# A change to a kernel

A Trainium2 kernel in Tile. Each change is traced through the code before it is run; then its result is given, and at the end why.

## The inputs

The reference program's inputs, by name, type and shape:

~~~text
x: float32 [8, 512, 32, 32]
L0_conv_norm_w: float32 [512]
L0_conv_norm_b: float32 [512]
L0_conv_qkv_w: float32 [1536, 512]
L0_conv_qkv_b: float32 [1536]
L0_conv_proj_w: float32 [512, 512]
L0_conv_proj_b: float32 [512]
L1_conv_gn_gamma: float32 [512]
L1_conv_gn_beta: float32 [512]
L1_conv_wq: float32 [512, 512]
L1_conv_bq: float32 [512]
L1_conv_wk: float32 [512, 512]
L1_conv_bk: float32 [512]
L1_conv_wv: float32 [512, 512]
L1_conv_bv: float32 [512]
L1_conv_wo: float32 [512, 512]
L1_conv_bo: float32 [512]
~~~

## The kernel

This version passes the check below. Parts that the changes do not touch are left out, as marked.

~~~python
from contextlib import ExitStack
import concourse.bass as bass
import concourse.tile as tile
from concourse import mybir
from concourse._compat import with_exitstack
from concourse.masks import make_identity
FP = mybir.dt.float32
AF = mybir.ActivationFunctionType
ALU = mybir.AluOpType
AX = mybir.AxisListType
PSUM = bass.MemoryType.PSUM
PE = mybir.EngineType.PE
ACT = mybir.EngineType.Activation
DVE = mybir.EngineType.DVE
P = 128
C = 512
NC = C // P
N = 1024
NT = N // P
HALF = 512
HD = 64
GS = 16
GQ0 = 256
GQ1 = 512
EPS = 1e-5
MOST = 1e15
V_NW0, V_NB0, V_BQ0, V_BK0, V_BV0, V_BP0 = (NC * i for i in range(6))
# ... lines 28 to 42 left out
):
    nc = tc.nc
    B = x.shape[0]
    const = ctx.enter_context(tc.tile_pool(name="const", bufs=1))
    tpool = ctx.enter_context(tc.tile_pool(name="t", bufs=34))
    wpool = ctx.enter_context(tc.tile_pool(name="w", bufs=3))
    dram = ctx.enter_context(tc.tile_pool(name="dram", bufs=1, space=bass.MemoryType.DRAM))
    upool = ctx.enter_context(tc.tile_pool(name="u", bufs=5))
    onepool = ctx.enter_context(tc.tile_pool(name="one", bufs=1))
    accpool = ctx.enter_context(tc.tile_pool(name="acc", bufs=2))
    small = ctx.enter_context(tc.tile_pool(name="small", bufs=2))
    psum = ctx.enter_context(tc.tile_pool(name="psum", bufs=2, space=PSUM))
    def banks(tag, name):
        return psum.tile([P, 2, HALF], FP, tag=tag, name=name)
    def tile2(name):
        return tpool.tile([P, 2, HALF], FP, tag="t", name=name)
    def tile_u(name):
        return upool.tile([P, HALF], FP, tag="u", name=name)
    def quarters_of(name):
        return [[tile2(f"{name}_{i}{j}") for j in range(2)] for i in range(2)]
    def piece(ts, cc, half):
        return ts[cc // 2][half][:, cc % 2, :]
    def quarter_of(of, b, i, half):
        src = of[b].rearrange("(i u p) h w -> i p u (h w)", i=2, p=P)
        return src[i][:, :, half * HALF : (half + 1) * HALF]
    def load_x(b, queue):
        xs = quarters_of(f"x_{b}")
        for half in range(2):
            for i in range(2):
                queue.dma_start(xs[i][half], quarter_of(x, b, i, half))
        return xs
    def load_raw(src, name, queue):
        chunks = []
        for half in range(2):
            t = tile2(f"{name}_{half}")
            rows = src[half * 2 * P : (half + 1) * 2 * P]
            queue.dma_start(t, rows.rearrange("(cc p) o -> p cc o", p=P))
            chunks += [t[:, 0, :], t[:, 1, :]]
        return chunks
    vec = const.tile([P, 12 * NC], FP, tag="vec", name="vec")
# ... lines 83 to 85 left out
    in_group = const.tile([P, P // GS, GS], FP, tag="in_group", name="in_group")
# ... lines 87 to 95 left out
    in_sample = const.tile([P, P], FP, tag="in_sample", name="in_sample")
    nc.gpsimd.memset(in_sample, 1.0 / C)
    minus_half = const.tile([P, NC], FP, tag="minus_half", name="minus_half")
    nc.gpsimd.memset(minus_half, -0.5)
    ones = const.tile([P, P], FP, tag="ones", name="ones")
    nc.gpsimd.memset(ones, 1.0)
    extent = const.tile([P, B * (NC + 1) * 2 * 2], FP, tag="extent", name="extent")
    extents = iter(range(extent.shape[1]))
    A_PARTS = ["A11", "A12", "A22", "S1", "S2", "S3", "S4"]
    def parts_of(t, width):
        t = t.rearrange("p (a k o) -> p a k o", a=len(A_PARTS), o=width)
        return {a: t[:, n, :, :] for n, a in enumerate(A_PARTS)}
    def finish(parts, a21):
        nc.vector.tensor_tensor(parts["S1"], a21, parts["A22"], ALU.add)
        nc.vector.tensor_tensor(parts["S2"], parts["S1"], parts["A11"], ALU.subtract)
        nc.vector.tensor_tensor(parts["S3"], parts["A11"], a21, ALU.subtract)
        nc.vector.tensor_tensor(parts["S4"], parts["A12"], parts["S2"], ALU.subtract)
    W_SIZE = len(A_PARTS) * C
    stored = {}
    class Weight:
        def __init__(self, name, sources):
            self.name, self.sources = name, sources
            self.tile = wpool.tile([P, W_SIZE], FP, tag="w", name=f"w_{name}")
            self.parts, self.rest, at = [], [], 0
            for src, col, width in sources:
                size = len(A_PARTS) * 2 * width
                self.parts.append(parts_of(self.tile[:, at : at + size], width))
                at += size
            if name in stored:
                nc.sync.dma_start(self.tile, stored[name])
        def load(self, queue):
            for (src, col, width), parts in zip(self.sources, self.parts):
                rest = tile2(f"rest_{self.name}")[:, :, :width]
                self.rest.append(rest)
                for i in range(2):
                    for j in range(2):
                        cols = src[j * 2 * P : (j + 1) * 2 * P, i * 2 * P + col : i * 2 * P + col + width]
                        to = rest if (i, j) == (1, 0) else parts[f"A{i + 1}{j + 1}"]
                        queue.dma_start(to, cols.rearrange("(k p) o -> p k o", p=P))
        def finish(self):
            for parts, rest in zip(self.parts, self.rest):
                finish(parts, rest)
            stored[self.name] = dram.tile([P, W_SIZE], FP, tag=self.name, name=f"stored_{self.name}")
            nc.sync.dma_start(stored[self.name], self.tile)
    WQ0, WK0, WV0 = (w_qkv0[:, i * C : (i + 1) * C] for i in range(3))
    SOURCES = {
# ... lines 142 to 148 left out
    def load_first(name, queue):
        w = Weight(name, SOURCES[name])
        w.load(queue)
        return w
    waiting = [load_first("qk02", nc.scalar), load_first("v0", nc.sync)]
    nq1, nk1 = load_raw(n_q1, "nq1", nc.scalar), load_raw(n_k1, "nk1", nc.sync)
    coming = []
# ... lines 156 to 159 left out
    def next_weight():
        w = waiting.pop(0)
        if coming:
            name = coming.pop(0)
            waiting.append(Weight(name, SOURCES[name]) if name in stored else load_first(name, nc.sync))
        return w
    turn = [0]
    def evacuate(dst, src):
        turn[0] += 1
        if turn[0] % 2:
            nc.vector.tensor_copy(dst, src)
        else:
            nc.scalar.copy(dst, src)
    def group_average(stat, name):
        ps = banks("s", f"ps_{name}")[:, 0, :]
        nc.tensor.matmul(
            ps[:, :NC], in_group.rearrange("p g s -> p (g s)"), stat, start=True, stop=True
        )
        mean = small.tile([P, NC], FP, tag="mean", name=f"mean_{name}")
        nc.vector.tensor_copy(mean, ps[:, :NC])
        return mean
    def sample_average(stat, name):
        ps = banks("s", f"ps_{name}")[:, 0, :]
        nc.tensor.matmul(ps[:, :NC], in_sample, stat, start=True, stop=True)
        mean = small.tile([P, 1], FP, tag="mean1", name=f"mean_{name}")
        nc.vector.tensor_reduce(mean, ps[:, :NC], AX.X, ALU.add)
        return mean
    class Norm:
        def __init__(self, xs, w, b, average, name):
            self.xs, self.w, self.b, self.average, self.name = xs, w, b, average, name
            self.part = small.tile([P, NC, 2, 6], FP, tag="part", name=f"part_{name}")
            self.stat = small.tile([P, 2, NC], FP, tag="stat", name=f"stat_{name}")
            self.width = NC if average is group_average else 1
        def tile(self, tag, width=None):
            return small.tile([P, width or self.width], FP, tag=tag, name=f"{tag}_{self.name}")
        def of_half(self, cc, half):
            nc.vector.bn_stats(self.part[:, cc, half, :], piece(self.xs, cc, half))
        def of_channels(self, cc):
            nc.vector.bn_aggr(
                self.stat[:, :, cc], self.part[:, cc, :, :].rearrange("p i s -> p (i s)")
            )
        def mean_of_all(self):
            self.mean = self.average(self.stat[:, 0, :], f"m_{self.name}")
            spread = self.spread = self.tile("spread", NC)
            if self.width == 1:
                nc.vector.tensor_scalar(spread, self.stat[:, 0, :], self.mean, None, ALU.subtract)
            else:
                nc.vector.tensor_tensor(spread, self.stat[:, 0, :], self.mean, ALU.subtract)
            nc.vector.tensor_tensor(spread, spread, spread, ALU.mult)
            nc.vector.tensor_tensor(spread, spread, self.stat[:, 1, :], ALU.add)
        def variance_of_all(self):
            var = self.average(self.spread, f"v_{self.name}")
            rstd = self.tile("rstd")
            nc.vector.tensor_scalar(rstd, var, EPS, None, ALU.add)
            nc.gpsimd.tensor_tensor(rstd, rstd, minus_half[:, : self.width], ALU.pow)
            scale = self.scale = self.tile("scale", NC)
            shift = self.shift = self.tile("shift", NC)
            w, b = vec[:, self.w : self.w + NC], vec[:, self.b : self.b + NC]
            if self.width == 1:
                nc.vector.tensor_scalar(scale, w, rstd, None, ALU.mult)
                nc.vector.tensor_scalar(shift, scale, self.mean, None, ALU.mult)
            else:
                nc.vector.tensor_tensor(scale, rstd, w, ALU.mult)
                nc.vector.tensor_tensor(shift, self.mean, scale, ALU.mult)
            nc.vector.tensor_tensor(shift, b, shift, ALU.subtract)
        def normed(self, hs):
            for half in range(2):
                for cc in range(NC):
                    h, x = piece(hs, cc, half), piece(self.xs, cc, half)
                    scale, shift = self.scale[:, cc : cc + 1], self.shift[:, cc : cc + 1]
                    if cc % 2:
                        nc.scalar.activation(h, x, AF.Identity, bias=shift, scale=scale)
                    else:
                        nc.vector.tensor_scalar(h, x, scale, shift, ALU.mult, ALU.add)
    def norm0(xs, b):
        return Norm(xs, V_NW0, V_NB0, group_average, f"0_{b}")
    def norm1(xs, b):
        return Norm(xs, V_NW1, V_NB1, sample_average, f"1_{b}")
    class Combined:
        def __init__(self, name):
            self.parts = {f"T{i}": tile2(f"t{i}_{name}") for i in range(1, 5)}
        def first(self, quarters):
            (b11, b12), (b21, b22) = quarters
            self.parts.update(B11=b11, B21=b21, B22=b22)
            nc.vector.tensor_tensor(self.parts["T1"], b12, b11, ALU.subtract)
            nc.vector.tensor_tensor(self.parts["T2"], b22, self.parts["T1"], ALU.subtract)
            self.b12 = b12
        def second(self):
            p = self.parts
            nc.vector.tensor_tensor(p["T3"], p["B22"], self.b12, ALU.subtract)
            nc.vector.tensor_tensor(p["T4"], p["B21"], p["T2"], ALU.subtract)
    def combined(quarters, name):
        c = Combined(name)
        c.first(quarters)
        c.second()
        return c.parts
    def strassen(multiply, done, name):
        def two(tag, n, *parts):
            o = banks(tag, f"ps_{name}_{n}")
            for i, (a, b) in enumerate(parts):
                multiply(o[:, i, :], a, b)
            return o[:, 0, :], o[:, 1, :]
        def plus(bank, u, what):
            t = tile_u(f"{what}_{name}")
            nc.vector.tensor_tensor(t, bank, u, ALU.add)
            return t
        p1, p2 = two("o", 0, ("A11", "B11"), ("A12", "B21"))
        u1 = tile_u(f"u1_{name}")
        nc.scalar.copy(u1, p1)
        done(0, 0, p2, u1)
        yield
        o = banks("s", f"ps_{name}_1")
        p5, p6 = o[:, 0, :], o[:, 1, :]
        multiply(p5, "S1", "T1")
        yield
        multiply(p6, "S2", "T2")
        u2 = plus(p6, u1, "u2")
        u4 = plus(p5, u2, "u4")
        yield
        p7, p4 = two("o", 2, ("S3", "T3"), ("A22", "T4"))
        u3 = plus(p7, u2, "u3")
        done(1, 1, p5, u3)
        done(1, 0, p4, u3)
        yield
        p3, _ = two("s", 3, ("S4", "B22"))
        done(0, 1, p3, u4)
        yield
    def in_turn(*groups):
        for g in groups:
            yield from g
    def together(*groups):
        groups = list(groups)
        while groups:
            for g in list(groups):
                if next(g, g) is g:
                    groups.remove(g)
                else:
                    yield
    def at_steps(steps, hooks):
        n = -1
        for n, _ in enumerate(steps):
            for hook in hooks.get(n, []):
                hook()
        assert n >= max(hooks, default=-1)
    def by_channels(w, c, bs):
        def multiply(bank, a, b):
            for k in range(2):
                nc.tensor.matmul(
                    bank, w[a][:, k, c * P : (c + 1) * P], bs[b][:, k, :],
                    start=k == 0, stop=k == 1,
                )
        return multiply
    def by_positions(w, n2, bs):
        def multiply(bank, a, b):
            for u in range(2):
                n = 2 * n2 + u
                for k in range(2):
                    nc.tensor.matmul(
                        bank[:, u * 2 * P : (u + 1) * 2 * P], bs[b][:, k, n * P : (n + 1) * P],
                        w[a][:, k, :], start=k == 0, stop=k == 1,
                    )
        return multiply
    def make_channels(w, c, oc, bs, bias, to, name):
        def done(i, half, bank, u):
            n = oc + 2 * i
            nc.vector.scalar_tensor_tensor(
                to(n, half), bank, bias[:, n : n + 1], u, ALU.add, ALU.add
            )
        return strassen(by_channels(w, c, bs), done, f"{name}_{oc}")
    def make_v(w, n2, bs, vs, name):
        def pairs(t):
            return t.rearrange("p (u o) -> p u o", u=2)
        def done(i, half, bank, u):
            v = vs[2 * half + n2][:, :, i * 2 * P : (i + 1) * 2 * P]
            nc.vector.tensor_tensor(v, pairs(bank), pairs(u), ALU.add)
        return strassen(by_positions(w, n2, bs), done, f"{name}_{n2}")
    def bias_through(w, v_bias, bias, name):
        t = const.tile([P, NC], FP, tag=name, name=name)
        ps = banks("s", f"ps_{name}")[:, 0, :]
        for oc in range(NC):
            for cc in range(NC):
                nc.tensor.matmul(
                    ps[:, oc : oc + 1], w(cc, oc), vec[:, v_bias + cc : v_bias + cc + 1],
                    start=cc == 0, stop=cc == NC - 1,
                )
        if bias is None:
            nc.vector.tensor_copy(t, ps[:, :NC])
        else:
            nc.vector.tensor_tensor(t, ps[:, :NC], vec[:, bias : bias + NC], ALU.add)
        return t
    def square_of(chunks):
        return lambda cc, oc: chunks[cc][:, oc * P : (oc + 1) * P]
    def square_of_parts(w):
        def square(cc, oc):
            i, j = oc // 2, cc // 2
            a = w.rest[0] if (i, j) == (1, 0) else w.parts[0][f"A{i + 1}{j + 1}"]
            return a[:, cc % 2, oc % 2 * P : (oc % 2 + 1) * P]
        return square
    def product(a, b, name):
        w = Weight(name, SOURCES[name])
        w.rest = [tile2(f"rest_{name}")[:, :, : 2 * P]]
        for j in range(2):
            ps = banks("o", f"ps_{name}_{j}")
            for k in range(2):
                to = 2 * j + k
                for cc in range(NC):
                    nc.tensor.matmul(
                        ps[:, k, :], a[cc][:, to * P : (to + 1) * P], b[cc],
                        start=cc == 0, stop=cc == NC - 1,
                    )
            evacuate(w.parts[0][f"A1{j + 1}"], ps[:, :, : 2 * P])
            evacuate(w.parts[0]["A22"] if j else w.rest[0], ps[:, :, 2 * P :])
        w.finish()
    def exponentials(s, factor, acc, first, name):
        p = tile2(f"p_{name}")
        nc.scalar.activation(p, s, AF.Exp, scale=factor)
        if first is not None:
            nc.vector.tensor_tensor(acc, first, p, ALU.add)
        return p
    def held(value, name):
        t = onepool.tile([P, HALF], FP, tag="held", name=f"held_{name}")
        n = next(extents)
        nc.scalar.activation(t, value, AF.Identity, accum_out=extent[:, n : n + 1])
    def one_over(ps, name):
        held(ps, f"sum_{name}")
        inv = accpool.tile([P, HALF], FP, tag="inv", name=f"inv_{name}")
        nc.vector.reciprocal(inv, ps)
        return inv
    def blank(n, name):
        return [tile2(f"{name}_{i}") for i in range(n)]
    def flat(t):
        return t.rearrange("p h n -> p (h n)")
    def pairs_qk(w, oc, bs, qs, ks, b):
        for ts, n, bias, name in [(qs, 0, V_BQ0, "q"), (ks, 1, V_BK0, "k")]:
            for i in (oc, oc + 2):
                ts[i] = tile2(f"{name}_0_{b}_{i}")
            yield make_channels(
                w.parts[n], 0, oc, bs, vec[:, bias : bias + NC],
                lambda chunk, half, ts=ts: ts[chunk][:, half, :], f"{name}_0_{b}",
            )
    ORDER = [0, 2, 1, 3]
    def layer0(bs, qs, ks, b, load_next, norm_next):
        vs = blank(NT // 2, f"v_0_{b}")
        w = next_weight().parts[0]
        hooks = {}
        if norm_next is not None:
            load_next()
            for n in range(NC):
                hooks[n + 4] = [lambda cc=n, half=half: norm_next().of_half(cc, half) for half in range(2)]
            hooks[8] = [lambda cc=cc: norm_next().of_channels(cc) for cc in range(NC)]
        at_steps(in_turn(*[make_v(w, n2, bs, vs, f"v_0_{b}") for n2 in range(2)]), hooks)
        vs = [vs[nt // 2][:, nt % 2, :] for nt in range(NT)]
        if b == 0:
            product(nq1, nk1, "wqk1")
            made["bias_q1"] = bias_through(square_of(nk1), V_BQ1, None, "bias_q1")
        os = quarters_of(f"o_0_{b}")
        bs_next = []
        accs, sums, parts, invs = {}, {}, {}, {}
        quarters = [(slice(i * HD, (i + 1) * HD), slice(j * HD, (j + 1) * HD), i, j)
                    for i in range(2) for j in range(2)]
        def scores(pair, g, kt):
            name = f"0_{b}_{pair}_{g}_{kt}"
            s = banks("s", f"s_{name}")
            for rows, cols, j, half in quarters:
                k0 = kt * P + half * HD
                nc.tensor.matmul(
                    s[cols, j, :], flat(ks[pair])[rows, k0 : k0 + HD],
                    qs[pair][rows, g, :], start=True, stop=True,
                )
            if kt == 1:
                first, accs[pair, g] = accs[pair, g], accpool.tile(
                    [P, 2, HALF], FP, tag="acc", name=f"acc_{name}"
                )
            else:
                first = accs.get((pair, g))
            p = exponentials(s, HD**-0.5, accs.get((pair, g)), first, name)
            if kt == 0:
                accs[pair, g] = p
            return p
        def values(pair, g, kt, p):
            if kt == 0:
                sums[pair, g] = banks("o", f"ps_o_0_{b}_{pair}_{g}")
            o = sums[pair, g]
            for rows, cols, half, j in quarters:
                c0 = pair * P + j * HD
                nc.tensor.matmul(
                    o[cols, half, :], vs[kt][rows, c0 : c0 + HD], p[rows, j, :],
                    start=kt == 0, stop=kt == NT - 1,
                )
            if kt == NT - 1:
                part = tile_u(f"part_o_{b}_{pair}_{g}")
                nc.scalar.copy(part, o[:, 1, :])
                nc.vector.tensor_tensor(part, o[:, 0, :], part, ALU.add)
                parts[pair, g] = part
        def divide(pair, g, tag="o"):
            name = f"0_{b}_{pair}_{g}"
            ps = banks(tag, f"ps_sum_{name}")[:, 0, :]
            for j in range(2):
                nc.tensor.matmul(
                    ps[j * HD : (j + 1) * HD, :], ones[:, :HD], accs[pair, g][:, j, :],
                    start=True, stop=True,
                )
            inv = invs[pair, g] = one_over(ps, name)
            nc.vector.tensor_tensor(piece(os, pair, g), parts.pop((pair, g)), inv, ALU.mult)
        units = [(pair, g, kt) for pair in ORDER for g in range(2) for kt in range(NT)]
        ps = {}
        def score(i):
            ps[i] = scores(*units[i])
        w = next_weight()
        if b == 0:
            w.finish()
            waiting[0].finish()
            made["bias0"] = bias_through(square_of_parts(waiting[0]), V_BV0, V_BP0, "bias0")
        hooks = {8: [lambda: score(0), lambda: score(1)]}
        if norm_next is not None:
            hooks[0] = [lambda: norm_next().mean_of_all()]
            hooks[2] = [lambda: norm_next().variance_of_all()]
            combine = Combined(f"0_{b + 1}")
            hooks[3] = [lambda: norm_next().normed(norm_next().xs)]
            hooks[5] = [lambda: combine.first(norm_next().xs)]
            hooks[7] = [combine.second]
            bs_next = combine.parts
        at_steps(in_turn(*pairs_qk(w, 1, bs, qs, ks, b)), hooks)
        xs = load_x(b, nc.sync)
        norm = norm1(xs, b)
        comb = {}
        def combine1():
            for i in range(1, 5):
                comb[f"T{i}"] = tile2(f"t{i}_p_{b}")
            (b11, b12), (b21, b22) = os
            comb.update(B11=b11, B21=b21, B22=b22)
            nc.vector.tensor_tensor(comb["T1"], b12, b11, ALU.subtract)
        def combine2(k):
            (b11, b12), (b21, b22) = (tuple(t[:, k, :] for t in row) for row in os)
            t1, t2, t3, t4 = (comb[f"T{i}"][:, k, :] for i in range(1, 5))
            nc.vector.tensor_tensor(t2, b22, t1, ALU.subtract)
            nc.vector.tensor_tensor(t3, b22, b12, ALU.subtract)
            nc.vector.tensor_tensor(t4, b21, t2, ALU.subtract)
        last = len(units) - 1
        for i in range(2, len(units) + 2):
            if i < len(units):
                score(i)
            values(*units[i - 2], ps.pop(i - 2))
            if i >= 5 and units[i - 5][2] == NT - 1:
                divide(*units[i - 5][:2])
                if units[i - 5][:2] == (1, 1):
                    combine1()
                    combine2(0)
            if i >= 9 and units[i - 9][2] == NT - 1:
                at = units[i - 9][:2]
                held(invs.pop(at), f"inv_0_{b}_{at[0]}_{at[1]}")
        bias = made["bias0"]
        def project(w, c):
            def done(i, half, bank, u):
                chunk = c + 2 * i
                t, x = tile_u(f"p_{b}_{chunk}_{half}"), piece(xs, chunk, half)
                nc.vector.scalar_tensor_tensor(
                    t, bank, bias[:, chunk : chunk + 1], u, ALU.add, ALU.add
                )
                nc.vector.tensor_tensor(x, x, t, ALU.add)
                norm.of_half(chunk, half)
            return strassen(by_channels(w, c, comb), done, f"p_0_{b}_{c}")
        def end():
            divide(*units[last][:2], tag="s")
            combine2(1)
        w = next_weight().parts[0]
        at_steps(together(project(w, 0), project(w, 1)), {0: [end]})
        for cc in range(NC):
            norm.of_channels(cc)
        for at in list(invs):
            held(invs.pop(at), f"inv_0_{b}_{at[0]}_{at[1]}")
        return xs, norm, bs_next
    def attention1(xs, hs, bs, b):
        qs = blank(NC, f"q_1_{b}")
        w = next_weight().parts[0]
        at_steps(in_turn(*[
            make_channels(
                w, c, c, bs, made["bias_q1"], lambda chunk, half: qs[chunk][:, half, :], f"q_1_{b}"
            )
            for c in range(2)
        ]), {})
        vs = blank(NT // 2, f"v_1_{b}")
        w = next_weight().parts[0]
        at_steps(in_turn(*[make_v(w, n2, bs, vs, f"v_1_{b}") for n2 in range(2)]), {})
        vs = [vs[nt // 2][:, nt % 2, :] for nt in range(NT)]
        accs = {}
        def scores(g, kt2):
            name = f"1_{b}_{g}_{kt2}"
            s = banks("s", f"s_{name}")
            for j in range(2):
                kt = 2 * kt2 + j
                for cc in range(NC):
                    nc.tensor.matmul(
                        s[:, j, :], piece(hs, cc, kt // 4)[:, kt % 4 * P : (kt % 4 + 1) * P],
                        qs[cc][:, g, :], start=cc == 0, stop=cc == NC - 1,
                    )
            if kt2 == 1:
                first, accs[g] = accs[g], accpool.tile(
                    [P, 2, HALF], FP, tag="acc", name=f"acc_{name}"
                )
            else:
                first = accs.get(g)
            p = exponentials(s, C**-0.5, accs.get(g), first, name)
            if kt2 == 0:
                accs[g] = p
            return p
        def values(g, ps):
            for oc2 in range(NC // 2):
                o = banks("o", f"ps_o_1_{b}_{oc2}_{g}")
                for j in range(2):
                    oc = 2 * oc2 + j
                    for kt in range(NT):
                        nc.tensor.matmul(
                            o[:, j, :], vs[kt][:, oc * P : (oc + 1) * P], ps[kt // 2][:, kt % 2, :],
                            start=kt == 0, stop=kt == NT - 1,
                        )
                    if oc == 0:
                        t = banks("o", f"ps_sum_1_{b}_{g}")[:, 0, :]
                        for i in range(2):
                            nc.tensor.matmul(t, ones, accs[g][:, i, :], start=i == 0, stop=i == 1)
                        inv = one_over(t, f"1_{b}_{g}")
                        held(inv, f"inv_1_{b}_{g}")
                for j in range(2):
                    oc = 2 * oc2 + j
                    t, x = tile_u(f"o_1_{b}_{oc}_{g}"), piece(xs, oc, g)
                    nc.vector.tensor_tensor(t, o[:, j, :], inv, ALU.mult)
                    nc.vector.scalar_tensor_tensor(
                        x, t, made["bias1"][:, oc : oc + 1], x, ALU.add, ALU.add
                    )
        ps0 = [scores(0, kt2) for kt2 in range(NT // 2)]
        ps1 = [scores(1, 0)]
        values(0, ps0)
        ps1 += [scores(1, kt2) for kt2 in range(1, NT // 2)]
        values(1, ps1)
    made = {}
    with tc.manual_schedule(engines={PE, ACT, DVE}):
        norm = norm0(xs_next, 0)
        for cc in range(NC):
            norm.of_half(cc, 0)
            norm.of_half(cc, 1)
            norm.of_channels(cc)
        product(nv1, wo1, "wvo1")
        made["bias1"] = bias_through(square_of(wo1), V_BV1, V_BO1, "bias1")
        norm.mean_of_all()
        norm.variance_of_all()
        norm.normed(xs_next)
        for w in waiting:
            w.finish()
        bs = combined(xs_next, "0_0")
        qs, ks = [None] * NC, [None] * NC
        at_steps(in_turn(*pairs_qk(next_weight(), 0, bs, qs, ks, 0)), {})
        for b in range(B):
            ahead = []
            def load_next():
                ahead.append(norm0(load_x(b + 1, nc.sync), b + 1))
            norm_next = (lambda: ahead[0]) if b + 1 < B else None
            xs, norm, bs = layer0(bs, qs, ks, b, load_next, norm_next)
            qs, ks = [None] * NC, [None] * NC
            hs, combine = quarters_of(f"h_1_{b}"), Combined(f"1_{b}")
            steps = [
                norm.mean_of_all, norm.variance_of_all, lambda: norm.normed(hs),
                lambda: combine.first(hs), combine.second,
            ]
            if b + 1 < B:
                at_steps(
                    in_turn(*pairs_qk(next_weight(), 0, bs, qs, ks, b + 1)),
                    {n + 1: [step] for n, step in enumerate(steps)},
                )
            else:
                for step in steps:
                    step()
            attention1(xs, hs, combine.parts, b)
            for half in range(2):
                for i in range(2):
                    nc.sync.dma_start(quarter_of(out, b, i, half), xs[i][half])
        assert next(extents, None) is None
        good = small.tile([P, 1], FP, tag="good", name="good")
        nc.vector.tensor_reduce(good, extent, AX.X, ALU.add)
        nc.vector.tensor_scalar(good, good, MOST, None, ALU.is_le)
        ps = banks("o", "ps_good")[:, 0, :]
        nc.tensor.matmul(ps[:, 0:1], ones, good, start=True, stop=True)
        nc.vector.tensor_copy(flag, ps[0:1, 0:1])
@with_exitstack
# ... lines 643 to 654 left out
):
    nc = tc.nc
    B = x.shape[0]
    const = ctx.enter_context(tc.tile_pool(name="m_const", bufs=1))
    xpool = ctx.enter_context(tc.tile_pool(name="m_x", bufs=NC))
    hpool = ctx.enter_context(tc.tile_pool(name="m_h", bufs=NC))
    qkpool = ctx.enter_context(tc.tile_pool(name="m_qk", bufs=NC))
    vpool = ctx.enter_context(tc.tile_pool(name="m_v", bufs=NT))
    ppool = ctx.enter_context(tc.tile_pool(name="m_p", bufs=3))
    ptpool = ctx.enter_context(tc.tile_pool(name="m_pt", bufs=2))
    small = ctx.enter_context(tc.tile_pool(name="m_small", bufs=4))
    ps_s = ctx.enter_context(tc.tile_pool(name="m_ps_s", bufs=2, space=PSUM))
    ps_1 = ctx.enter_context(tc.tile_pool(name="m_ps_1", bufs=4, space=PSUM))
    rows = x.rearrange("b (cc p) h w -> (b cc) p (h w)", p=P)
    out_rows = out.rearrange("b (cc p) h w -> (b cc) p (h w)", p=P)
    def load_x(b):
        xs = []
        for cc in range(NC):
            t = xpool.tile([P, N], FP, tag="x", name=f"x_{cc}")
            nc.sync.dma_start(t, rows[bass.ds(b * NC + cc, 1)].rearrange("o p n -> p (o n)"))
            xs.append(t)
        return xs
    vec = const.tile([P, 12 * NC], FP, tag="vec", name="vec")
    nc.sync.dma_start(vec, vectors)
    def load_w(src, name, queue):
        t = const.tile([P, NC, src.shape[1]], FP, tag=name, name=name)
        queue.dma_start(t, src.rearrange("(cc p) o -> p cc o", p=P))
        return t
# ... lines 683 to 690 left out
    ident = const.tile([P, P], FP, tag="ident", name="ident")
    make_identity(nc, ident)
    in_group = const.tile([P, P // GS, GS], FP, tag="in_group", name="in_group")
# ... lines 694 to 702 left out
    in_sample = const.tile([P, P], FP, tag="in_sample", name="in_sample")
    nc.gpsimd.memset(in_sample, 1.0 / C)
    minus_half = const.tile([P, NC], FP, tag="minus_half", name="minus_half")
    nc.gpsimd.memset(minus_half, -0.5)
    turn = [0]
    def evacuate(dst, src):
        turn[0] += 1
        if turn[0] % 2:
            nc.vector.tensor_copy(dst, src)
        else:
            nc.scalar.copy(dst, src)
    def evacuate_plus(dst, src, bias):
        turn[0] += 1
        if turn[0] % 2:
            nc.vector.tensor_scalar(dst, src, bias, None, ALU.add)
        else:
            nc.scalar.activation(dst, src, AF.Identity, bias=bias)
    def average(stat, layer, name):
        ps = ps_1.tile([P, HALF], FP, tag="ps1", name=f"ps_{name}")
        mean = small.tile([P, NC], FP, tag="mean", name=f"mean_{name}")
# ... lines 723 to 735 left out
    def norm(xs, layer, weight, bias, name):
        stat = small.tile([P, 2, NC], FP, tag="stat", name=f"stat_{name}")
        for cc in range(NC):
            part = small.tile([P, N // HALF, 6], FP, tag="part", name=f"part_{name}_{cc}")
# ... lines 740 to 743 left out
        spread = small.tile([P, NC], FP, tag="spread", name=f"spread_{name}")
# ... lines 745 to 748 left out
        rstd = small.tile([P, NC], FP, tag="rstd", name=f"rstd_{name}")
        nc.vector.tensor_scalar(rstd, var, EPS, None, ALU.add)
        nc.gpsimd.tensor_tensor(rstd, rstd, minus_half, ALU.pow)
        scale = small.tile([P, NC], FP, tag="scale", name=f"scale_{name}")
        nc.vector.tensor_tensor(scale, rstd, vec[:, weight : weight + NC], ALU.mult)
        shift = small.tile([P, NC], FP, tag="shift", name=f"shift_{name}")
        nc.vector.tensor_tensor(shift, mean, scale, ALU.mult)
        nc.vector.tensor_tensor(shift, vec[:, bias : bias + NC], shift, ALU.subtract)
        hs = []
        for cc in range(NC):
            h = hpool.tile([P, N], FP, tag="h", name=f"h_{name}_{cc}")
# ... lines 760 to 769 left out
    def channels(hs, w, oc, half, name):
        ps = ps_1.tile([P, HALF], FP, tag="ps1", name=f"ps_{name}_{oc}_{half}")
        for cc in range(NC):
            nc.tensor.matmul(
                ps, w[:, cc, oc * P : (oc + 1) * P], hs[cc][:, half * HALF : (half + 1) * HALF],
                start=cc == 0, stop=cc == NC - 1,
            )
        return ps
    def make_q(hs, w, oc, bias, factor, name):
        t = qkpool.tile([P, N], FP, tag="q", name=f"q_{name}_{oc}")
        for half in range(N // HALF):
            ps = channels(hs, w, oc, half, f"q_{name}")
            nc.vector.tensor_scalar(
                t[:, half * HALF : (half + 1) * HALF], ps, vec[:, bias + oc : bias + oc + 1],
                factor, ALU.add, ALU.mult,
            )
        return t
    def make_k(hs, w, oc, bias, name):
        t = qkpool.tile([P, N], FP, tag="k", name=f"k_{name}_{oc}")
        for half in range(N // HALF):
            ps = channels(hs, w, oc, half, f"k_{name}")
            nc.scalar.activation(
                t[:, half * HALF : (half + 1) * HALF], ps, AF.Identity,
                bias=vec[:, bias + oc : bias + oc + 1],
            )
        return t
    def make_v(hs, w, name):
        vs = []
        for nt in range(NT):
            t = vpool.tile([P, C], FP, tag="v", name=f"v_{name}_{nt}")
            ps = ps_1.tile([P, HALF], FP, tag="ps1", name=f"ps_v_{name}_{nt}")
            for cc in range(NC):
                nc.tensor.matmul(
                    ps, hs[cc][:, nt * P : (nt + 1) * P], w[:, cc, :],
                    start=cc == 0, stop=cc == NC - 1,
                )
            evacuate(t, ps)
            vs.append(t)
        return vs
    def softmax_of(pairs, qt, name):
        s = ps_s.tile([P, N], FP, tag="s", name=f"s_{name}")
        for half in range(N // HALF):
# ... lines 812 to 817 left out
        low = small.tile([P, 1], FP, tag="low", name=f"low_{name}")
        nc.vector.tensor_reduce(low, s, AX.X, ALU.max, negate=True)
        p = ppool.tile([P, N], FP, tag="p", name=f"p_{name}")
        total = small.tile([P, 1], FP, tag="total", name=f"total_{name}")
        nc.scalar.activation(p, s, AF.Exp, bias=low, accum_out=total)
        inv = small.tile([P, 1], FP, tag="inv", name=f"inv_{name}")
# ... lines 824 to 826 left out
    def transpose_to(dst, p, name):
        for g in range(2):
            ps = ps_1.tile([P, HALF // P, P], FP, tag="ps1", name=f"ps_t_{name}_{g}")
            for i in range(HALF // P):
                kt = g * (HALF // P) + i
                nc.tensor.transpose(ps[:, i, :], p[:, kt * P : (kt + 1) * P], ident)
            evacuate(dst[:, g * (HALF // P) : (g + 1) * (HALF // P), :], ps)
    def attend(units, first, then, last):
        ahead, behind = [], None
        for i in range(len(units) + 2):
# ... lines 837 to 847 left out
    def attention0(hs, b):
        vs = make_v(hs, wv0, f"0_{b}")
        qs = [make_q(hs, wq0, oc, V_BQ0, HD**-0.5, f"0_{b}") for oc in range(NC)]
        ks = [make_k(hs, wk0, oc, V_BK0, f"0_{b}") for oc in range(NC)]
        pts = {}
        os = [None] * NC
        def first(pair, group, qt, j):
            rows = slice(j * HD, (j + 1) * HD)
            return softmax_of([(qs[pair][rows, :], ks[pair][rows, :])], qt, f"0_{b}_{pair}_{qt}_{j}")
        def then(pair, group, qt, j, p):
            if (pair, group) not in pts:
                pts[pair, group] = ptpool.tile(
                    [P, 2, NT, GQ0], FP, tag="pt", name=f"pt_0_{b}_{pair}_{group}"
                )
            at = qt * P - group * GQ0
            transpose_to(pts[pair, group][:, j, :, at : at + P], p, f"0_{b}_{pair}_{qt}_{j}")
            return (pair, group) if (j, at) == (1, GQ0 - P) else None
        def last(pair, group):
            pt = pts.pop((pair, group))
            if os[pair] is None:
                os[pair] = hpool.tile([P, N], FP, tag="h", name=f"o_0_{b}_{pair}")
            ps = ps_1.tile([P, HALF], FP, tag="ps1", name=f"ps_o_0_{b}_{pair}_{group}")
# ... lines 870 to 887 left out
    def attention1(hs, b):
        qs = [make_q(hs, wq1, oc, V_BQ1, C**-0.5, f"1_{b}") for oc in range(NC)]
        ks = [make_k(hs, wk1, oc, V_BK1, f"1_{b}") for oc in range(NC)]
        vs = make_v(hs, wv1, f"1_{b}")
        pts = {}
        os = [None] * NC
        def first(group, qt):
            return softmax_of(list(zip(qs, ks)), qt, f"1_{b}_{qt}")
        def then(group, qt, p):
            if group not in pts:
                pts[group] = ptpool.tile([P, NT, GQ1], FP, tag="pt", name=f"pt_1_{b}_{group}")
            at = qt * P - group * GQ1
            transpose_to(pts[group][:, :, at : at + P], p, f"1_{b}_{qt}")
            return (group,) if at == GQ1 - P else None
        def last(group):
            pt = pts.pop(group)
            for oc in range(NC):
                if os[oc] is None:
                    os[oc] = hpool.tile([P, N], FP, tag="h", name=f"o_1_{b}_{oc}")
                ps = ps_1.tile([P, HALF], FP, tag="ps1", name=f"ps_o_1_{b}_{oc}_{group}")
                for kt in range(NT):
                    nc.tensor.matmul(
                        ps, vs[kt][:, oc * P : (oc + 1) * P], pt[:, kt, :],
                        start=kt == 0, stop=kt == NT - 1,
                    )
                evacuate_plus(
                    os[oc][:, group * GQ1 : (group + 1) * GQ1], ps,
                    vec[:, V_BV1 + oc : V_BV1 + oc + 1],
                )
        per = GQ1 // P
        attend([(qt // per, qt) for qt in range(NT)], first, then, last)
        return os
    def project(xs, os, w, bias, name):
        for oc in range(NC):
            for half in range(N // HALF):
                cols = slice(half * HALF, (half + 1) * HALF)
                ps = channels(os, w, oc, half, name)
                nc.vector.scalar_tensor_tensor(
                    xs[oc][:, cols], ps, vec[:, bias + oc : bias + oc + 1], xs[oc][:, cols],
                    ALU.add, ALU.add,
                )
    with tc.For_i(0, B, 1) as b:
        xs = load_x(b)
# ... lines 931 to 934 left out
        for cc in range(NC):
# ... lines 936 to 938 left out
def kernel(**inputs):
# ... lines 940 to 942 left out
    def transposed(name):
        return np.ascontiguousarray(np.asarray(inputs[name]).T)
# ... lines 945 to 967 left out
    t = {
        n: nc.dram_tensor(f"in_{n}", a.shape, mybir.dt.from_np(a.dtype), kind="ExternalInput").ap()
        for n, a in arrays.items()
    }
    t["out"] = nc.dram_tensor("out", arrays["x"].shape, FP, kind="ExternalOutput").ap()
    both = ["x", "w_qkv0", "w_proj0", "w_o1", "vectors", "out"]
    with tile.TileContext(nc) as tc:
        with tc.tile_pool(name="flag", bufs=1) as pool:
            flag = pool.tile([1, 1], mybir.dt.int32, tag="flag", name="flag")
# ... lines 977 to 983 left out
~~~

## The check

Each version is built for the chip and then run in the instruction-level simulator with its race detector on. The run must end, and the outputs must be finite and agree with the reference within bounds. A version can fail by a data race, a semaphore race, a deadlock, NaN or inf, wrong values, a read of memory that it has not written, or a refusal by the build. The simulator fills memory that was never written with NaN and refuses most reads of bytes that still belong to an earlier tile. Tile gives a tile its slot at its first write; tiles of one tag take their slots in the order in which the code first writes them, while other ready work may be reordered; a deadlock over slots is found when the kernel is built.

## Change 1, to the kernel above

~~~diff
--- before.py
+++ after.py
@@ -237,9 +237,11 @@
         return Norm(xs, V_NW1, V_NB1, sample_average, f"1_{b}")
     class Combined:
         def __init__(self, name):
-            self.parts = {f"T{i}": tile2(f"t{i}_{name}") for i in range(1, 5)}
+            self.name, self.parts = name, {}
         def first(self, quarters):
             (b11, b12), (b21, b22) = quarters
+            for i in range(1, 5):
+                self.parts[f"T{i}"] = tile2(f"t{i}_{self.name}")
             self.parts.update(B11=b11, B21=b21, B22=b22)
             nc.vector.tensor_tensor(self.parts["T1"], b12, b11, ALU.subtract)
             nc.vector.tensor_tensor(self.parts["T2"], b22, self.parts["T1"], ALU.subtract)
@@ -253,7 +255,7 @@
         c.first(quarters)
         c.second()
         return c.parts
-    def strassen(multiply, done, name):
+    def strassen(multiply, done, name, last="s"):
         def two(tag, n, *parts):
             o = banks(tag, f"ps_{name}_{n}")
             for i, (a, b) in enumerate(parts):
@@ -281,7 +283,7 @@
         done(1, 1, p5, u3)
         done(1, 0, p4, u3)
         yield
-        p3, _ = two("s", 3, ("S4", "B22"))
+        p3, _ = two(last, 3, ("S4", "B22"))
         done(0, 1, p3, u4)
         yield
     def in_turn(*groups):
@@ -319,13 +321,13 @@
                         w[a][:, k, :], start=k == 0, stop=k == 1,
                     )
         return multiply
-    def make_channels(w, c, oc, bs, bias, to, name):
+    def make_channels(w, c, oc, bs, bias, to, name, last="s"):
         def done(i, half, bank, u):
             n = oc + 2 * i
             nc.vector.scalar_tensor_tensor(
                 to(n, half), bank, bias[:, n : n + 1], u, ALU.add, ALU.add
             )
-        return strassen(by_channels(w, c, bs), done, f"{name}_{oc}")
+        return strassen(by_channels(w, c, bs), done, f"{name}_{oc}", last)
     def make_v(w, n2, bs, vs, name):
         def pairs(t):
             return t.rearrange("p (u o) -> p u o", u=2)
@@ -390,12 +392,12 @@
     def flat(t):
         return t.rearrange("p h n -> p (h n)")
     def pairs_qk(w, oc, bs, qs, ks, b):
-        for ts, n, bias, name in [(qs, 0, V_BQ0, "q"), (ks, 1, V_BK0, "k")]:
+        for ts, n, bias, name, last in [(qs, 0, V_BQ0, "q", "s"), (ks, 1, V_BK0, "k", "o" if oc else "s")]:
             for i in (oc, oc + 2):
                 ts[i] = tile2(f"{name}_0_{b}_{i}")
             yield make_channels(
                 w.parts[n], 0, oc, bs, vec[:, bias : bias + NC],
-                lambda chunk, half, ts=ts: ts[chunk][:, half, :], f"{name}_0_{b}",
+                lambda chunk, half, ts=ts: ts[chunk][:, half, :], f"{name}_0_{b}", last,
             )
     ORDER = [0, 2, 1, 3]
     def layer0(bs, qs, ks, b, load_next, norm_next):
@@ -470,7 +472,7 @@
             w.finish()
             waiting[0].finish()
             made["bias0"] = bias_through(square_of_parts(waiting[0]), V_BV0, V_BP0, "bias0")
-        hooks = {8: [lambda: score(0), lambda: score(1)]}
+        hooks = {8: [lambda: score(0)], 9: [lambda: score(1)]}
         if norm_next is not None:
             hooks[0] = [lambda: norm_next().mean_of_all()]
             hooks[2] = [lambda: norm_next().variance_of_all()]
@@ -529,68 +531,111 @@
         for at in list(invs):
             held(invs.pop(at), f"inv_0_{b}_{at[0]}_{at[1]}")
         return xs, norm, bs_next
-    def attention1(xs, hs, bs, b):
-        qs = blank(NC, f"q_1_{b}")
+    def attention1(xs, bs, b, at_values):
+        qs = quarters_of(f"q_1_{b}")
         w = next_weight().parts[0]
         at_steps(in_turn(*[
             make_channels(
-                w, c, c, bs, made["bias_q1"], lambda chunk, half: qs[chunk][:, half, :], f"q_1_{b}"
+                w, c, c, bs, made["bias_q1"], lambda chunk, half: piece(qs, chunk, half), f"q_1_{b}"
             )
             for c in range(2)
         ]), {})
         vs = blank(NT // 2, f"v_1_{b}")
         w = next_weight().parts[0]
-        at_steps(in_turn(*[make_v(w, n2, bs, vs, f"v_1_{b}") for n2 in range(2)]), {})
-        vs = [vs[nt // 2][:, nt % 2, :] for nt in range(NT)]
-        accs = {}
-        def scores(g, kt2):
-            name = f"1_{b}_{g}_{kt2}"
-            s = banks("s", f"s_{name}")
-            for j in range(2):
-                kt = 2 * kt2 + j
-                for cc in range(NC):
+        (a11, a21), (a12, a22) = qs
+        q_parts = {"A11": a11, "A12": a12, "A22": a22}
+        def finish_q():
+            for i in range(1, 5):
+                q_parts[f"S{i}"] = tile2(f"s{i}_q_{b}")
+            finish(q_parts, a21)
+        at_steps(in_turn(*[make_v(w, n2, bs, vs, f"v_1_{b}") for n2 in range(2)]), {1: [finish_q]})
+        ps = [[[tile2(f"p_1_{b}_{j}{k}{i}") for i in range(2)] for k in range(2)] for j in range(2)]
+        acc = accpool.tile([P, 2, HALF], FP, tag="acc", name=f"acc_1_{b}")
+        seen, late = [[], []], []
+        def add_up(i, p):
+            seen[i].append(p)
+            if len(seen[i]) == 2:
+                nc.vector.tensor_tensor(acc[:, i, :], *seen[i], ALU.add)
+            elif len(seen[i]) > 2:
+                nc.vector.tensor_tensor(acc[:, i, :], acc[:, i, :], p, ALU.add)
+        def scores(t):
+            def multiply(bank, a, b):
+                for k in range(2):
                     nc.tensor.matmul(
-                        s[:, j, :], piece(hs, cc, kt // 4)[:, kt % 4 * P : (kt % 4 + 1) * P],
-                        qs[cc][:, g, :], start=cc == 0, stop=cc == NC - 1,
+                        bank, bs[b][:, k, t * P : (t + 1) * P], q_parts[a][:, k, :],
+                        start=k == 0, stop=k == 1,
                     )
-            if kt2 == 1:
-                first, accs[g] = accs[g], accpool.tile(
-                    [P, 2, HALF], FP, tag="acc", name=f"acc_{name}"
-                )
-            else:
-                first = accs.get(g)
-            p = exponentials(s, C**-0.5, accs.get(g), first, name)
-            if kt2 == 0:
-                accs[g] = p
-            return p
-        def values(g, ps):
-            for oc2 in range(NC // 2):
-                o = banks("o", f"ps_o_1_{b}_{oc2}_{g}")
-                for j in range(2):
-                    oc = 2 * oc2 + j
-                    for kt in range(NT):
-                        nc.tensor.matmul(
-                            o[:, j, :], vs[kt][:, oc * P : (oc + 1) * P], ps[kt // 2][:, kt % 2, :],
-                            start=kt == 0, stop=kt == NT - 1,
-                        )
-                    if oc == 0:
-                        t = banks("o", f"ps_sum_1_{b}_{g}")[:, 0, :]
-                        for i in range(2):
-                            nc.tensor.matmul(t, ones, accs[g][:, i, :], start=i == 0, stop=i == 1)
-                        inv = one_over(t, f"1_{b}_{g}")
-                        held(inv, f"inv_1_{b}_{g}")
-                for j in range(2):
-                    oc = 2 * oc2 + j
-                    t, x = tile_u(f"o_1_{b}_{oc}_{g}"), piece(xs, oc, g)
-                    nc.vector.tensor_tensor(t, o[:, j, :], inv, ALU.mult)
-                    nc.vector.scalar_tensor_tensor(
-                        x, t, made["bias1"][:, oc : oc + 1], x, ALU.add, ALU.add
+            def done(i, j, bank, u):
+                p = ps[j][t // 2][i][:, t % 2, :]
+                nc.vector.tensor_tensor(p, bank, u, ALU.add)
+                nc.scalar.activation(p, p, AF.Exp, scale=C**-0.5)
+                if late:
+                    add_up(*late.pop())
+                late.append((i, p))
+            return strassen(multiply, done, f"s_1_{b}_{t}")
+        at_steps(in_turn(*[scores(t) for t in range(NT // 2)]), {})
+        add_up(*late.pop())
+        tps = {f"T{n}": [tile2(f"t{n}_p_1_{b}_{k}") for k in range(2)] for n in range(1, 5)}
+        svs = {f"S{n}": tile2(f"s{n}_v_1_{b}") for n in range(1, 5)}
+        v_parts = [
+            {
+                "A11": vs[k][:, :, : 2 * P], "A12": vs[2 + k][:, :, : 2 * P],
+                "A22": vs[2 + k][:, :, 2 * P :],
+                **{n: flat(t).rearrange("p (h u o) -> p h u o", h=2, u=2)[:, k] for n, t in svs.items()},
+            }
+            for k in range(2)
+        ]
+        p_parts = [
+            {
+                "B11": ps[0][k][0], "B21": ps[1][k][0], "B22": ps[1][k][1],
+                **{n: t[k] for n, t in tps.items()},
+            }
+            for k in range(2)
+        ]
+        def finish_values(n):
+            for k in range(2):
+                a, b, a21, b12 = v_parts[k], p_parts[k], vs[k][:, :, 2 * P :], ps[0][k][1]
+                x, y, op = {
+                    1: (a21, a["A22"], ALU.add), 2: (a["S1"], a["A11"], ALU.subtract),
+                    3: (a["A11"], a21, ALU.subtract), 4: (a["A12"], a["S2"], ALU.subtract),
+                }[n]
+                nc.vector.tensor_tensor(a[f"S{n}"], x, y, op)
+                x, y = {
+                    1: (b12, b["B11"]), 2: (b["B22"], b["T1"]), 3: (b["B22"], b12), 4: (b["B21"], b["T2"]),
+                }[n]
+                nc.vector.tensor_tensor(b[f"T{n}"], x, y, ALU.subtract)
+        invs = []
+        def sums():
+            t = banks("s", f"ps_sum_1_{b}")
+            for i in range(2):
+                nc.tensor.matmul(t[:, i, :], ones, acc[:, i, :], start=True, stop=True)
+            for i in range(2):
+                invs.append(one_over(t[:, i, :], f"1_{b}_{i}"))
+        def values(c):
+            def multiply(bank, a, b):
+                for kt in range(NT // 2):
+                    nc.tensor.matmul(
+                        bank, v_parts[kt // 2][a][:, kt % 2, c * P : (c + 1) * P],
+                        p_parts[kt // 2][b][:, kt % 2, :], start=kt == 0, stop=kt == NT // 2 - 1,
                     )
-        ps0 = [scores(0, kt2) for kt2 in range(NT // 2)]
-        ps1 = [scores(1, 0)]
-        values(0, ps0)
-        ps1 += [scores(1, kt2) for kt2 in range(1, NT // 2)]
-        values(1, ps1)
+            def done(i, j, bank, u):
+                if not invs:
+                    sums()
+                chunk = c + 2 * i
+                t, x = tile_u(f"o_1_{b}_{chunk}_{j}"), piece(xs, chunk, j)
+                nc.vector.tensor_tensor(t, bank, u, ALU.add)
+                nc.vector.tensor_tensor(t, t, invs[j], ALU.mult)
+                nc.vector.scalar_tensor_tensor(
+                    x, t, made["bias1"][:, chunk : chunk + 1], x, ALU.add, ALU.add
+                )
+            return strassen(multiply, done, f"o_1_{b}_{c}")
+        finish_values(1)
+        hooks = {1: [lambda: finish_values(2)], 3: [lambda: finish_values(3)], 5: [lambda: finish_values(4)]}
+        for n, more in at_values.items():
+            hooks.setdefault(n, []).extend(more)
+        at_steps(together(values(0), values(1)), hooks)
+        for i, inv in enumerate(invs):
+            held(inv, f"inv_1_{b}_{i}")
     made = {}
     with tc.manual_schedule(engines={PE, ACT, DVE}):
         norm = norm0(xs_next, 0)
@@ -623,12 +668,21 @@
             if b + 1 < B:
                 at_steps(
                     in_turn(*pairs_qk(next_weight(), 0, bs, qs, ks, b + 1)),
-                    {n + 1: [step] for n, step in enumerate(steps)},
+                    {n + 2: [step] for n, step in enumerate(steps)},
                 )
             else:
                 for step in steps:
                     step()
-            attention1(xs, hs, combine.parts, b)
+            at_values = {}
+            if b + 1 < B:
+                hs_next, again, combine_next = load_x(b + 1, nc.sync), ahead[0], Combined(f"again_{b}")
+                again.xs = hs_next
+                at_values = {
+                    6: [lambda: again.normed(hs_next)], 8: [lambda: combine_next.first(hs_next)],
+                    9: [combine_next.second],
+                }
+                bs = combine_next.parts
+            attention1(xs, combine.parts, b, at_values)
             for half in range(2):
                 for i in range(2):
                     nc.sync.dma_start(quarter_of(out, b, i, half), xs[i][half])
~~~

### Trace

1. The diff, in order.
   - `Combined`: the T1..T4 tiles (tag "t") are created in `first`.
   - `strassen` and `make_channels`: a `last` PSUM tag for p3.
   - `pairs_qk`: k with `oc` = 1 uses "o" for p3.
   - layer0: score(0) and score(1) move to hooks 8 and 9.
   - `attention1`: q becomes quarters with S1..S4. Scores run as Strassen into eight `ps` tiles. Row sums go to one `acc`. Values run as Strassen with eight T tiles and four S tiles.
   - Main loop: hooks shift to n + 2. x of b + 1 is loaded again before `attention1`, then normed and combined inside its values. `bs` is replaced.
   - `tpool` keeps `bufs=34`.

2. Hook ranges. `pairs_qk` gives two generators of five yields, so n runs 0..9. Keys 8 and 9 satisfy `assert n >= max(hooks, default=-1)`. The main loop's keys are 2..6. `together(values(0), values(1))` also yields ten times, so keys up to 9 are legal. The scores run 4 * 5 = 20 steps without hooks. These close.

3. PSUM. Each `banks` tile is 2 * 512 * 4 = 4096 bytes, two banks. Tags "s" and "o" with two slots each take 8 banks. In k of `oc` = 1, p3 in "o" follows p1/p2 and p7/p4, whose readers are issued before it. `sums()` takes an "s" slot in the first `done` of values(0), with its two `one_over` reads issued right behind it, before p5 wants "s". No cycle is seen there.

4. Extents. The tile has B * 5 * 4 = 20B columns. layer0 uses eight sums and eight inverses, 16. `attention1` uses two sums and two inverses, 4. The total of 20 per sample satisfies `next(extents, None) is None`.

5. Score algebra. q quarters come as `(a11, a21), (a12, a22) = qs`. `piece(qs, chunk, half)` puts channel pair i and query half in `qs[i][half]`. The product needs A[query half][channel pair], so A21 is `qs[0][1]`, which the unpacking gives. The lhsT is `bs[b][:, k, t * P : (t + 1) * P]`, giving rows of key positions within a key half, and the rhs is the q part. In `done(i, j, ...)`, i is the query half and j the key half; it writes `ps[j][t // 2][i][:, t % 2, :]`. This is consistent. The first `tensor_tensor` takes one PSUM input, `bank`, and u from SBUF, which the Trainium skill allows for VectorE.

6. Row sums. `late` delays each add by one, the leftover is added after the scores, and each i receives 2 * 4 = 8 tiles, which is NT = 8 key tiles. `acc[:, i, :]` is first written from two seen tiles. All bytes have a writer before `ones` multiplies them.

7. Values algebra. v tile `vs[2 * half + n2]` holds key tiles 2*n2 and 2*n2 + 1 of that half. `v_parts[k]` takes A11 from `vs[k]`, A12 from `vs[2 + k]`, and A21 from the upper columns of `vs[k]`, the transposed block layout that a weight's `A{i+1}{j+1}` also has. B11 = `ps[0][k][0]`, B12 = `ps[0][k][1]`, and B21 and B22 come from `ps[1]`. Hook 1 supplies S2/T2 before p6 of values(0): step 2 computes p5, hooks at 3 supply S3/T3, and hooks at 5 supply S4/T4. In `together`, n = 2 is p5 of values(0), n = 4 is p6, and n = 6 is p7/p4. S2/T2 (n = 1), S3/T3 (n = 3) and T4/S4 (n = 5) all precede. This closes.

8. Slots of tag "t", taking a sample with b + 1 < B. The question is whether 34 hold everything in the new `attention1`. Live on entry:
   - `xs`, 4, still updated in the values' `done`.
   - q and k of sample b + 1, chunks 0 and 2: 4, read in the next layer0.
   - `hs_next`, 4. `load_x(b + 1, nc.sync)` is traced before `attention1`, and the tiles are read only from hook 6 of the values.
   - `hs`: B11, B21, B22, 3. The fourth is free after `combine.second`.
   - T1..T4 of `combine`, 4.

   The sum is 19. The old x of b + 1 and its T tiles are last read in `pairs_qk(..., 0, bs, ...)`, so they leave.

9. Continue. q quarters add 4, giving 23. `vs` adds 4, giving 27, and `finish_q` adds S1..S4 for 31. After `finish`, a21 has no further reader, giving 30. Up to here it fits.

10. The scores. For t = 0, `done` writes `ps[j][0][i]`, four tiles: 34. For t = 1, t // 2 = 0, so the same four are used. For t = 2, t // 2 = 1 and the first `done(0, 0, p2, u1)` writes `ps[0][1][0]`, the 35th tile.

11. Can any slot come free before that write? Every `scores(t)`, t = 3 included, reads A11, A12, A22, S1..S4 and B11, B21, B22, T1..T4, so those 14 stay until t = 3 ends. `vs` and the four `ps` of k = 0 are read in `finish_values` and `values`. `xs` is used in the values' `done`, q and k later still, and `hs_next` in hook 6. So 14 + 4 + 4 + 4 + 4 + 4 = 34, none releasable.

12. Could `hs_next` take its slots later? Its DMAs on `nc.sync` are outside `engines={PE, ACT, DVE}`, but tiles of one tag are first written in code order, and `hs_next` is written before the q quarters. So it holds its four from the start. The DVE, in manual order, waits at the write of `ps[0][1][0]` for a release that depends on matmuls and DVE instructions behind it. That is a cycle.

13. The last sample, without q/k and `hs_next`, peaks at 38 - 8 = 30 and fits. The fault needs B of at least 2; the loop over samples and the prefetch exist for it.

14. The values phase for comparison: `xs` 4, q/k 4, `hs_next` 4, `vs` 4, `ps` 6 after T3 (B12 gone), T 8, S 4, which is 34 and just fits. At hook 8, values(0) has finished and values(1) lacks only S4 * B22, so slots exist for the four new T tiles. Only the scores phase is over, by 38 against 34.

15. Weighing: algebra, hooks, PSUM and extents close. The slot shortage in the scores is certain on every schedule when B > 1, and it is met when the kernel is built. The forecast is a deadlock over the "t" slots at t = 2 of the scores of the first sample.

Verdict before the run: it deadlocks (chance of passing: 10 in 100).

### Result

The version deadlocked.

~~~text
DeadlockException: Deadlock detected!
Tile w_qk02_2368 (needed by I-2369, InstDMACopy from kernel.py::125) is waiting for a slot of tag 'w' of pool 'w' (bufs=3); all of that tag's slots are held by w_p0_2252, w_qk13_1816, w_v0_1750.
Tile p_1_0_010_1916 (needed by I-2003, InstTensorTensor from kernel.py::570) is waiting for a slot of tag 't' of pool 't' (bufs=34); all of that tag's slots are held by h_1_0_00_1632, h_1_0_10_1634, h_1_0_11_1635, k_0_1_0_1640, k_0_1_2_1641, p_1_0_000_1914, p_1_0_001_1915, p_1_0_100_1918, p_1_0_101_1919, q_0_1_0_1638, q_0_1_2_1639, q_1_0_00_1746, q_1_0_10_1748, q_1_0_11_1749, s1_q_0_1835, s2_q_0_1836, s3_q_0_1837, s4_q_0_1838, t1_1_0_1708, t2_1_0_1709, t3_1_0_1710, t4_1_0_1711, v_1_0_0_1812, v_1_0_1_1813, v_1_0_2_1814, v_1_0_3_1815, x_0_00_657, x_0_01_658, x_0_10_659, x_0_11_660, x_1_00_1738,  [cut]
Tile ps_s_1_0_3_0_2034 (needed by I-2035, InstMatmult from kernel.py::564) is waiting for a slot of tag 'o' of pool 'psum' (bufs=2); all of that tag's slots are held by ps_s_1_0_2_0_1996, ps_s_1_0_2_2_2015.
If the tiles on a line above must be live at the same time, raise bufs= for their tag or give some of them another tag.
  line 1028, in kernel: with tile.TileContext(nc) as tc:
~~~

## Trying a fix

Steps 8 to 12 found it: `p_1_0_010_1916` is `ps[0][1][0]`, refused by tag 't' with `bufs=34`; the holder list is cut after `x_1_00_1738`, the early `hs_next`. The waits on 'w' and 'o' follow. A repair must load `hs_next` after the scores.

~~~diff
--- before.py
+++ after.py
@@ -676,8 +676,10 @@
             at_values = {}
             if b + 1 < B:
-                hs_next, again, combine_next = load_x(b + 1, nc.sync), ahead[0], Combined(f"again_{b}")
-                again.xs = hs_next
+                again, combine_next = ahead[0], Combined(f"again_{b}")
+                def load_again():
+                    again.xs = load_x(b + 1, nc.sync)
                 at_values = {
-                    6: [lambda: again.normed(hs_next)], 8: [lambda: combine_next.first(hs_next)],
+                    0: [load_again],
+                    6: [lambda: again.normed(again.xs)], 8: [lambda: combine_next.first(again.xs)],
                     9: [combine_next.second],
                 }
~~~

The scores now peak at 34: 14 operands, 8 of `xs` and q/k, 4 of `vs`, 8 of `ps`. Their 14 operands are freed before the load at hook 0 needs slots. The values then hold at most 20 + 4 + 12 - 2 = 34, even with no T or S tile freed early. Hook 6 still follows the load. A later fault that this deadlock hid is the main risk; the tight count is the lesser one. Chance of passing: 85 in 100.

The patched version passed the check.

The run confirms that the slot waits are gone and that no later fault hid behind them; it does not confirm the counted peaks, and the patched version was not run on a chip. The try's bound of 34 for the values leaves out the four T tiles of `combine_next`, first written at hooks 8 and 9. They fit because the eight T tiles of the values have their last readers by step 7, before those hooks. "A repair must load `hs_next` after the scores" is too strong: a first write after the last new `ps` tile, at t = 2, would do. The patch cures the fault and gives up the reload's overlap with the q, v and score steps.

## Why change 1 failed

Tag "t" has `bufs=34`, and a tile takes its slot at its first write, in code order within the tag; the message and the stated slot behaviour give the rule. Before the change, `attention1` reloaded no x and kept the p tiles of at most one query half and the first of the next. The patched load asks for slots after every `ps` tile, and the scores' operands free them without it.

On a chip. The build stops while the instructions are being ordered, so no program exists and nothing reaches a chip.

The trace in hindsight. The verdict before the run was right, and steps 8 to 12 decided it. The printed holders agree with the count: three q quarters without `q_1_0_01`, three h quarters without `h_1_0_01`, and four p tiles. The list is cut after `x_1_00_1738`, but the 30 holders before it plus four x_1 tiles make 34.

Step 13 left B open; the x_1 and q_0_1 tiles in the message show that B is at least 2. Step 14's 34 counts every T and S tile as live together. T1 and S1 have their last readers before hook 5, so the values phase needs fewer, and the patched version fits.

To carry over. When a change keeps more tiles of one tag live across a phase, count the live tiles at each first write in that phase. Include a prefetch whose tiles are written before the phase but read only after it.
